# A change to a kernel

A Trainium2 kernel in raw Bass. Each change is traced through the code before it is run; then its result is given, and at the end why.

## The inputs

From the reference program:

~~~python
kernel_name = 'mk_vit_tower_cls_d1_tok_img1024_r4_d450f7'
~~~

The reference program's inputs, by name, type and shape:

~~~text
x: float32 [128, 3, 224, 224]
cls_tok: float32 [1, 1, 256]
L0_tok_W: float32 [256, 768]
L0_tok_b: float32 [256]
L0_attn_W_DQ: float32 [128, 16]
L0_attn_W_UQ: float32 [16, 128]
L0_attn_W_DKV: float32 [256, 16]
L0_attn_W_UKV: float32 [32, 256]
L0_attn_W_QR: float32 [64, 16]
L0_attn_W_KR: float32 [64, 16]
L0_attn_W_O: float32 [16, 16]
L0_attn_q_norm_w: float32 [16]
L0_attn_k_norm_w: float32 [16]
L0_ffn_cn_w1: float32 [256, 256]
L0_ffn_cn_b1: float32 [256]
L0_ffn_cn_w2: float32 [256, 128]
L0_ffn_cn_b2: float32 [128]
L0_ffn_cn_w3: float32 [128, 64]
L0_ffn_cn_b3: float32 [64]
L0_ffn_cn_w4: float32 [64, 1]
L0_ffn_cn_b4: float32 [1]
L0_ffn_gc_w1: float32 [256, 128]
L0_ffn_gc_b1: float32 [128]
L0_ffn_gc_w2: float32 [128, 64]
L0_ffn_gc_b2: float32 [64]
L0_ffn_gc_w3: float32 [64, 1]
L0_ffn_gc_b3: float32 [1]
L0_ffn_adaptive_range: float32 [1]
~~~

## The kernel

This version passes the check below. Parts that the changes do not touch are left out, as marked.

~~~python
from contextlib import ExitStack
import concourse.bass as bass
from concourse import mybir
F32 = mybir.dt.float32
BF16 = mybir.dt.bfloat16
F32R = mybir.dt.float32r
ALU = mybir.AluOpType
ACT = mybir.ActivationFunctionType
AX = mybir.AxisListType
P = 128
D = 256
FT = D // P
H = 16
HD = D // H
SLOT = 32
# ... lines 16 to 22 left out
def build(nc, a, out):
    B, _, KT, NP = a["x"].shape
    T = NP + 1
    TS = [P, T - P]
    T1 = TS[1]
    TE = T + T % 2
    E1 = TE - P
    DL = a["wdq"].shape[0]
    NR = a["wqr"].shape[0]
    F1, F2, F3 = a["cn_w1"].shape[1], a["cn_w2"].shape[1], a["cn_w3"].shape[1]
    G1, G2 = a["gc_w1"].shape[1], a["gc_w2"].shape[1]
    N2 = 2 * T
    h1_dram = nc.dram_tensor("h1_scratch", (B, T, D), F32, kind="Internal").ap()
    mx_dram = nc.dram_tensor("mx_scratch", (2, H, T), F32, kind="Internal").ap()
    ctx = ExitStack()
    with ctx:
        def sb(name, shape, dt=F32):
            return ctx.enter_context(nc.sbuf_tensor(name, shape, dt))
        def sem(name):
# ... lines 42 to 48 stand in the diff
        ident = sb("ident", [P, P])
        ident_b = sb("ident_b", [P, P], BF16)
        ident_r = sb("ident_r", [P, P], F32R)
        mask0 = sb("mask0", [P, 4, P], BF16)
        mask1 = sb("mask1", [P, 2, E1], BF16)
        rms_eps = sb("rms_eps", [P, 1])
        power = sb("power", [P, 2 * H])
        wdq = sb("wdq", [DL, HD])
        wuqT = sb("wuqT", [DL, HD])
        wdkv = sb("wdkv", [P, 2, HD])
        wukvT = sb("wukvT", [P, 2, 2 * HD])
        wqr = sb("wqr", [NR, HD])
        wkr = sb("wkr", [NR, HD])
        woT = sb("woT", [HD, HD])
        a_v = sb("a_v", [HD, HD])
        small = sb("small", [HD, 4, HD])
        cn_w1 = sb("cn_w1", [P, FT, F1])
# ... lines 66 to 68 left out
        cn_w4r = sb("cn_w4r", [F3, P])
        cn_b1 = sb("cn_b1", [P, F1 // P])
        cn_b2 = sb("cn_b2", [F2, 1])
        cn_b3 = sb("cn_b3", [F3, 1])
        cn_b4 = sb("cn_b4", [P, 2])
        gc_w1 = sb("gc_w1", [P, FT, G1])
        gc_w2 = sb("gc_w2", [G1, G2])
        gc_w3 = sb("gc_w3", [G2, 1])
        gc_w3r = sb("gc_w3r", [G2, P])
        gc_b1 = sb("gc_b1", [G1, 1])
        gc_b2 = sb("gc_b2", [G2, 1])
        gc_b3 = sb("gc_b3", [P, 2])
        ar = sb("ar", [P, 1])
        sign = sb("sign", [P, 1])
# ... lines 83 to 89 stand in the diff
        mv = sb("mv", [P, 2, 2])
        ve = sb("ve", [P, 2, 1])
        rstd = sb("rstd", [P, 2, 1])
        hn = sb("hn", [P, 2, D])
        hnT = sb("hnT", [P, FT, T])
        qkv = sb("qkv", [P, 4, 2, 4, H, HD + 1])
        sq = sb("sq", [P, 2, 2, H, HD])
        ss = sb("ss", [P, 2, 2 * H])
        ls = sb("ls", [P, 2, 2 * H])
        rs = sb("rs", [P, 2, 2 * H])
        xh = sb("xh", [P, 2, 2 * H])
        y2 = sb("y2", [P, 2, 2 * H])
        rms = sb("rms", [P, 2, 2 * H])
        mx = sb("mx", [P, 2, H])
        p0 = sb("p0", [P, 4, 4, T])
        p1 = sb("p1", [P, 4, 4, T1])
        ctxT = sb("ctxT", [P, HG, T])
        rden = sb("rden", [P, 2, H])
        att = sb("att", [P, 2, D])
        mv2 = sb("mv2", [P, 2, 4, 2])
        with ExitStack() as first:
# ... lines 111 to 118 left out
            mxT = sb0("mxT", [H, T], F32R)
        hl = sb("hl", [P, 2, 2, 2, D])
        hk = sb("hk", [P, 2, 2, 2, D])
        st2 = sb("st2", [P, 2, 4, 6])
        ve2 = sb("ve2", [P, 2, 4])
        rstd2 = sb("rstd2", [P, 2, 4])
        hn2 = sb("hn2", [P, 2, 4, D])
        X = sb("X", [P, 2, 3, FT, N2])
        gsum = sb("gsum", [P, 2, FT, 2])
        ga1 = sb("ga1", [G1, 2, 2])
        ga2 = sb("ga2", [G2, 2, 2])
        gth = sb("gth", [P, 2, 2])
        alpha = sb("alpha", [P, 2, 2])
        a1 = sb("a1", [P, 2, F1 // P, N2])
        a2 = sb("a2", [F2, 2, N2])
        a3 = sb("a3", [F3, 2, N2])
        th = sb("th", [P, 2, N2])
        base = sb("base", [P, 2, FT, N2])
        u0 = sb("u0", [P, 2, N2])
        u1 = sb("u1", [P, 2, N2])
        SETS = ((0, 1, 2), (3, 4, 5))
        SBANK = (6, 7, 0, 1, 2, 3, 0, 1, 2, 3, 0, 1)
        W = (6, 7)
        KB, QB = (3, 4, 0, 5), (1, 2, 3, 4)
        HB = (4, 5)
        PB = ((4, 6), (7, 5))
        MB, CB = 0, (1, 2)
        s_w = sem("weights_loaded")
        s_blk = sem("qkv_blocks_loaded")
        s_cp = sem("pool_constants")
        s_cv = sem("dve_constants")
        s_k2 = sem("k2_spare_cleared")
        s_pw = sem("weight_products_ready")
# ... lines 152 to 158 stand in the diff
        ve_done = sem("ve_done")
        rstd_done = sem("rstd_done")
        hn_ready = sem("hn_ready")
        hnT_done = sem("hnT_transposed")
        hnT_ready = sem("hnT_ready")
        qkv_done = sem("qkv_done")
        qkv_ready = sem("qkv_ready")
        sq_ready = sem("sq_ready")
        ss_ready = sem("ss_ready")
        ls_ready = sem("log_ready")
        rs_ready = sem("rs_ready")
        xh_ready = sem("xh_ready")
        y2_ready = sem("y2_ready")
# ... lines 172 to 189 left out
        s_max = sem("scores_max")
# ... lines 191 to 207 left out
            two("bn2"), two("mv2"), two("ve2"), two("rstd2"), two("hn2"))
        x_done, x_ready, gsum_ready = two("x_transposed"), two("x_ready"), two("gsum_ready")
        g_done, g_ready, alpha_ready = two("g_done"), two("g_ready"), two("alpha_ready")
        l_done, l_ready = two("layer_done"), two("layer_ready")
        base_ready, u0_ready, u1_ready = two("base_ready"), two("u0_ready"), two("u1_ready")
        x0_new, x1_new = two("x0_new"), two("x1_new")
        y_done, y_ready = two("y_transposed"), two("y_ready")
        PAIRS = B // 4
        def pairs(eng, body):
            for i in range(PAIRS):
                body(i, i > 0, i < PAIRS - 1)
        def state(cyc):
            return 2 - cyc % 2 if cyc else 0
# ... lines 221 to 228 stand in the diff
            (wqr[:], a["wqr"]), (wkr[:], a["wkr"]), (woT[:], a["woT"]),
            (cn_w1[:], a["cn_w1"].rearrange("(t p) m -> p t m", p=P)),
            (cn_w2[:], a["cn_w2"].rearrange("(t p) m -> p t m", p=P)),
            (cn_w3[:], a["cn_w3"]), (cn_w4[:], a["cn_w4"]),
            (cn_b1[:], a["cn_b1"]),
            (cn_b2[:], a["cn_b2"].rearrange("(p o) -> p o", o=1)),
            (cn_b3[:], a["cn_b3"].rearrange("(p o) -> p o", o=1)),
            (cn_b4[:, 0:1], a["cn_b4"].partition_broadcast(P)),
            (gc_w1[:], a["gc_w1"].rearrange("(t p) m -> p t m", p=P)),
            (gc_w2[:], a["gc_w2"]), (gc_w3[:], a["gc_w3"]),
            (gc_b1[:], a["gc_b1"].rearrange("(p o) -> p o", o=1)),
            (gc_b2[:], a["gc_b2"].rearrange("(p o) -> p o", o=1)),
# ... lines 241 to 250 stand in the diff
        def later(m, n):
            return not isinstance(m, int) or m >= n
        @block.sync
# ... lines 254 to 263 stand in the diff
                sp.wait_ge(h1_ready, m * 2 + 2)
                sp.dma_start(h1_dram[m, P:T, :], h1[0:T1, par, 1, :]).then_inc(h1_stored[par], 16)
            load_x(0, 0)
            load_x(1, 1)
            sp.wait_ge(s_cv, 1)
            sp.wait_ge(s_pwc, 5)
            for n in range(8):
                sp.dma_start(w_qkv[HD * n:HD * n + HD, :, n, :], small[:, :, :]).then_inc(s_blk, 16)
            sp.wait_ge(s_cv, N_CV)
            def pad(dst, src, pairs_, s):
                for c in range(2):
                    rows = slice(c * P // 2, c * P // 2 + P // 2)
                    sp.dma_start(dst[rows, c, pairs_, :].bitcast(F32), src[rows, pairs_, :].bitcast(F32)).then_inc(s, 16)
            def max_rows(m):
                sp.wait_ge(mxT_ready, m + 1)
                sp.dma_start(mx_dram[m % 2], mxT[:].bitcast(F32)).then_inc(mx_stored, 16)
                sp.wait_ge(mx_stored, m * 16 + 16)
                sp.wait_ge(qZ_loaded, m * 32 + 32)
                for c in range(2):
                    row = c * P // 2 + 3 * HD
                    sp.dma_start(qZ[row:row + 1, c, :, 0:T].bitcast(F32),
                                 mx_dram[m % 2:m % 2 + 1, c:H:2, :]).then_inc(mx_loaded, 16)
            def step(n, r):
                par = 1 - r % 2
                if there(n - 2):
                    max_rows(n - 2)
                if there(n - 3):
                    store_h1(n - 3, par)
                if there(n - 1):
                    for half in range(2):
                        sp.wait_ge(kT_ready, n * 4 + 2 * half - 2)
                        pad(kZ, kT[:, par], slice(4 * half, 4 * half + 4), kZ_loaded[half])
                    if there(n - 2):
                        sp.wait_ge(t_done, n * 12 - 12)
# ... lines 298 to 306 stand in the diff
            def load2(dst, i, c, s):
                for t in range(2):
                    src = h1_dram[:, t * P:t * P + TS[t], :].rearrange("(g n) p d -> g p n d", n=2)
                    sp.dma_start(dst[0:TS[t], c, t, :, :], src[i * 2 + c]).then_inc(s[c], 16)
            for c in range(2):
                load2(hl, 0, c, hl_loaded)
                load2(hk, 0, c, hk_loaded)
            def store_out(i, c):
                for t in range(2):
                    sp.wait_ge(y_ready[c], i * 2 + t + 1)
                    dst = out[:, t * P:t * P + TS[t], :].rearrange("(g n) p d -> g p n d", n=2)
                    sp.dma_start(dst[i * 2 + c], hk[0:TS[t], c, t, :, :]).then_inc(out_stored[c], 16)
            def next_hl(i):
                for c in range(2):
                    sp.wait_ge(hn2_ready[c], i * 4)
                    load2(hl, i, c, hl_loaded)
            def store_and_next_hk(i):
                for c in range(2):
                    store_out(i, c)
                    sp.wait_ge(out_stored[c], i * 32 + 32)
# ... lines 327 to 335 left out
            for c in range(2):
                sp.wait_ge(out_stored[c], 32 * PAIRS)
        @block.gpsimd
        def _(pool):
            g = nc.gpsimd
            g.memset(ident[:], 0.0).then_inc(s_cp, 1)
# ... lines 342 to 346 left out
            for par in range(2):
                g.memset(ve[:, par, :], 0.0).then_inc(h1_stored[par], 1)
            pool.wait_ge(s_cp, 6)
            g.affine_select(out=ident[:], in_=ident[:], compare_op=ALU.not_equal, fill=1.0, base=0,
# ... lines 351 to 359 left out
            def norm(m, t):
                M = TS[t]
                n = m * 2 + t + 1
                wait(mv_ready, n)
                g.tensor_scalar(ve[:M, t, :], mv[:M, t, 1:2], LN_EPS, None, ALU.add).then_inc(ve_done, 1)
                pool.wait_ge(ve_done, n)
                g.tensor_tensor(rstd[:M, t, :], ve[:M, t, :], power[:M, 0:1], ALU.pow).then_inc(rstd_done, 1)
            def select(m, i):
                wait(e_done, m * 12 + 3 * i + 2)
                v = p0[:, i, :, 0:P]
                g.affine_select(out=v, in_=v, compare_op=ALU.is_ge, fill=0.0, base=0,
                                pattern=[[0, HG], [1, P]], channel_multiplier=-1).then_inc(m_done, 1)
                wait(e_done, m * 12 + 3 * i + 3)
                v = p1[:T1, i, :, :]
                g.affine_select(out=v, in_=v, compare_op=ALU.is_ge, fill=0.0, base=0,
                                pattern=[[0, HG], [1, T1]], channel_multiplier=-1).then_inc(m_done, 1)
            def k_weighted(m, r, t):
                M = TS[t]
# ... lines 378 to 383 left out
                g.tensor_tensor(k, k, qkv[:M, r, t, R, :, 0:HD], ALU.add).then_inc(k_ready, 1)
            def q_low_part(m, r, t):
                M = TS[t]
                wait(q_high, m * 2 + t + 1)
                g.tensor_tensor(q2[:M, t, :, 1, :], qkv[:M, r, t, Q, :, 0:HD], q2[:M, t, :, 0, :].bitcast(F32),
                                ALU.subtract).then_inc(q2_ready, 1)
            def residual(m, r):
                for t in range(2):
                    M = TS[t]
                    pool.wait_ge(att_ready, m * 2 + t + 1)
                    if later(m, 2):
                        pool.wait_ge(h1_stored[r % 2], m * 16 - 16 * (r % 2) + 1)
                    g.tensor_tensor(h1[:M, r % 2, t, :], h[:M, r, t, :], att[:M, t, :], ALU.add)\
                     .then_inc(h1_ready, 1)
# ... lines 398 to 415 stand in the diff
                    q_low_part(n, r, 1)
            pool.wait_ge(s_cv, N_CV)
            pool.wait_ge(s_w, N_W)
            images(pool, step)
            def norm2(i, c):
                wait(mv2_ready[c], i * 4 + 4)
                g.tensor_scalar(ve2[:, c, :], mv2[:, c, :, 1], LN_EPS, None, ALU.add).then_inc(ve2_done[c], 1)
                pool.wait_ge(ve2_done[c], i + 1)
                g.tensor_tensor(rstd2[:, c, :], ve2[:, c, :], power[:, 0:4], ALU.pow).then_inc(rstd2_done[c], 1)
            for i in range(PAIRS):
                for c in range(2):
                    norm2(i, c)
        @block.scalar
        def _(act):
# ... lines 430 to 432 left out
            def exps(m, i):
                b0, b1, b2 = SETS[i % 2]
                for jj in range(2):
                    act.wait_ge(t_done, m * 12 + 3 * i + jj + 1)
                    s.activation(p0[:, i, 2 * jj:2 * jj + 2, :],
                                 ps[:, (b0, b1)[jj], 0:2 * TE].rearrange("p (a b) -> p a b", b=TE)[:, :, 0:T],
# ... lines 439 to 442 left out
            def hnT_copy(m, t):
                act.wait_ge(hnT_done, m * 2 + t + 1)
                a, b = t * P, t * P + TS[t]
                copy(hnT[:, :, a:b], ps[:, HB[t], 0:N2].rearrange("p (f n) -> p f n", f=FT)[:, :, a:b])\
                    .then_inc(hnT_ready, 1)
            def qkv_copy(m, r, t, g):
                M = TS[t]
                bank = ps[:M, PB[t][g], :]
                act.wait_ge(qkv_done, m * 4 + 2 * t + g + 1)
                s.activation(sq[:M, t].rearrange("p s (f g h) d -> p g (s f) (h d)", f=FT, g=2)[:, g],
                             bank[:, 0:D].rearrange("p (a e) -> p a e", a=4), ACT.Square).then_inc(sq_ready, 1)
                copy(qkv[:M, r, t, :, :, 0:HD].rearrange("p s (f g h) d -> p g (s f) h d", f=FT, g=2)[:, g],
                     bank.rearrange("p (a h d) -> p a h d", a=8, d=HD)).then_inc(qkv_ready, 1)
# ... lines 456 to 460 left out
            def q_high_part(m, r, t):
                M = TS[t]
# ... lines 463 to 465 left out
            def ctx_copy(m, jj, done):
                act.wait_ge(pv_done, m * 2 + jj + 1)
                copy(ctxT[:, 2 * jj:2 * jj + 2, :], ps[:, W[jj], 0:N2].rearrange("p (a b) -> p a b", b=T))\
                    .then_inc(done, 1)
            def kT_copy(m, par, b):
                act.wait_ge(qk_transposed, m * 8 + b + 1)
                copy(kT[:, par, 2 * b:2 * b + 2, :], ps[:, KB[b], 0:2 * TE].rearrange("p (a b) -> p a b", b=TE))\
# ... lines 473 to 514 left out
            act.wait_ge(s_cv, N_CV)
            act.wait_ge(s_cp, 10)
            images(act, step)
            def x_copy(i, c):
                for f in range(FT):
                    act.wait_ge(x_done[c], i * 2 + f + 1)
                    copy(X[:, c, 0, f, :], ps[:, 4 * c + f, 0:N2]).then_inc(x_ready[c], 1)
            def gnet(i, c, l):
                act.wait_ge(g_done[c], i * 3 + l + 1)
                if l == 0:
                    s.activation(ga1[:, c, :], ps[:G1, 4 * c + 3, 0:2], ACT.Gelu, bias=gc_b1[:, 0:1],
                                 scale=1.0 / T).then_inc(g_ready[c], 1)
                elif l == 1:
# ... lines 528 to 532 left out
            def layer(i, c, cyc, l):
# ... lines 534 to 539 left out
                elif l == 1:
# ... lines 541 to 543 left out
                elif l == 2:
# ... lines 545 to 575 left out
                        x_copy(i + 1, 1)
                    if last:
                        gnet(i + 1, 0, 2)
                        gnet(i + 1, 1, 1)
            for c in range(2):
                x_copy(0, c)
            for l in range(3):
                for c in range(2):
                    gnet(0, c, l)
            pairs(act, pass2)
            layer(PAIRS - 1, 1, CYCLES - 1, 2)
            layer(PAIRS - 1, 1, CYCLES - 1, 3)
        @block.vector
        def _(dve):
# ... lines 590 to 596 stand in the diff
            v.memset(ss[:], 1.0).then_inc(s_cv, 1)
            v.memset(k2[:, :, :, 0:3, :].bitcast(F32), 0.0).then_inc(s_cv, 1)
            v.memset(k2[:, :, :, 3, :].bitcast(F32), 0.0).then_inc(s_k2, 1)
            dve.wait_ge(s_k2, 1)
            v.memset(k2[:, :, :, 3, 0:1].bitcast(F32), 1.0).then_inc(s_cv, 1)
            for b in W:
                v.memset(ps[:, b, :], 0.0).then_inc(s_cv, 1)
# ... lines 604 to 611 stand in the diff
            v.tensor_copy(ident_b[:], ident[:]).then_inc(s_cv, 1)
            v.tensor_copy(ident_r[:], ident[:]).then_inc(s_cv, 1)
            v.tensor_copy(cn_w4r[:], cn_w4[:, 0:1].to_broadcast([F3, P]))
            v.tensor_copy(gc_w3r[:], gc_w3[:, 0:1].to_broadcast([G2, P]))
            v.tensor_scalar(cn_b4[:, 1:2], cn_b4[:, 0:1], 0.5, None, ALU.mult)
            v.tensor_scalar(gc_b3[:, 1:2], gc_b3[:, 0:1], 0.5, None, ALU.mult)
            v.tensor_scalar(c_tf[:], sign[:], ar[:, 0:1], 0.3, ALU.mult, ALU.mult).then_inc(s_cv, 1)
            v.tensor_scalar(c_gf[:], sign[:], ar[:, 0:1], 0.7, ALU.mult, ALU.mult).then_inc(s_cv, 1)
            v.tensor_scalar(c_base[:], sign[:], 0.1, None, ALU.mult).then_inc(s_cv, 1)
            dve.wait_ge(s_pw, 4)
            v.tensor_copy(small[:, Q, :], ps[:HD, 0, 0:HD]).then_inc(s_pwc, 1)
            v.tensor_copy(small[:, K, :], ps[:HD, 1, 0:HD]).then_inc(s_pwc, 1)
            v.tensor_copy(a_v[:], ps[:HD, 2, 0:HD]).then_inc(s_pwc, 1)
            v.tensor_tensor(small[:, R, :], ps[:HD, 3, 0:HD], wq_row[:HD, :], ALU.mult).then_inc(s_pwc, 1)
            dve.wait_ge(s_pw, 5)
# ... lines 627 to 637 stand in the diff
                dve.wait_ge(h_ready, n)
                v.bn_stats(st[:M, t, :], h[:M, par, t, :]).then_inc(bn_done, 1)
                dve.wait_ge(bn_done, n).then_inc(dve_waits, 1)
                v.bn_aggr(mv[:M, t, :], st[:M, t, :]).then_inc(mv_ready, 1)
            def hn_apply(m, par, t):
                M = TS[t]
                dve.wait_ge(rstd_done, m * 2 + t + 1)
                v.tensor_scalar(hn[:M, t, :], h[:M, par, t, :], mv[:M, t, 0:1], rstd[:M, t, :],
                                ALU.subtract, ALU.mult).then_inc(hn_ready, 1)
            def mxT_copy(m):
                dve.wait_ge(mx_transposed, m + 1)
                if m:
                    dve.wait_ge(mx_stored, m * 16)
                v.tensor_copy(mxT[:], ps[:H, MB, 0:T]).then_inc(mxT_ready, 1)
            def rms_sum(m, t):
                M = TS[t]
                dve.wait_ge(sq_ready, m * 4 + 2 * t + 2)
                v.tensor_reduce(ss[:M, t, :], sq[:M, t].rearrange("p s h d -> p (s h) d"), AX.X, ALU.add)\
                 .then_inc(ss_ready, 1)
            def rms_small(m):
                dve.wait_ge(ss_ready, m * 2 + 2)
                v.tensor_scalar(xh[:], ss[:], -0.5 / HD, -0.5 * RMS_EPS, ALU.mult, ALU.add).then_inc(xh_ready, 1)
# ... lines 660 to 665 left out
                v.scalar_tensor_tensor(rms[:], y2[:], 1.5, rs[:], ALU.add, ALU.mult).then_inc(rms_ready, 1)
            def rms_mul(m, r_, t):
                M = TS[t]
# ... lines 669 to 672 left out
            def k_sum(m, r, t):
                M = TS[t]
# ... lines 675 to 684 left out
            def attend(m):
                for t in range(2):
                    M = TS[t]
# ... lines 688 to 696 left out
            def maxima(m, i):
                n = m * 12 + 3 * i
                b0, b1, b2 = SBANK[3 * i:3 * i + 3]
                dve.wait_ge(s_done, n + 1)
                v.tensor_reduce(mx[:, 0, 4 * i:4 * i + 4], ps[:, b0, :].rearrange("p (a b) -> p a b", b=P),
                                AX.X, ALU.max, negate=True).then_inc(s_max, 1)
                for jj, b in enumerate((b1, b2)):
                    dve.wait_ge(s_done, n + 2 + jj)
                    v.tensor_reduce(mx[:T1, 1, 4 * i + 2 * jj:4 * i + 2 * jj + 2],
                                    ps[:T1, b, 0:2 * TE].rearrange("p (a b) -> p a b", b=TE),
                                    AX.X, ALU.max, negate=True).then_inc(s_max, 1)
            def step(n, r):
                xr = (r + 1) % 4
                if there(n):
                    rms_sum(n, 0)
# ... lines 712 to 732 stand in the diff
                    k_sum(n, r, 0)
                if there(n - 1):
                    maxima(n - 1, 2)
                if there(n):
                    k_sum(n, r, 1)
                if there(n - 1):
                    maxima(n - 1, 3)
                    mxT_copy(n - 1)
            images(dve, step)
            def stats2(i, c):
                dve.wait_ge(hl_loaded[c], i * 32 + 32)
                for k in range(4):
                    t, n = divmod(k, 2)
                    v.bn_stats(st2[:TS[t], c, k, :], hl[:TS[t], c, t, n, :]).then_inc(bn2_done[c], 1)
                dve.wait_ge(bn2_done[c], i * 4 + 4).then_inc(dve_waits, 1)
                for k in range(4):
                    M = TS[k // 2]
                    v.bn_aggr(mv2[:M, c, k, :], st2[:M, c, k, :]).then_inc(mv2_ready[c], 1)
            def apply2(i, c, first):
# ... lines 752 to 754 left out
                for k in range(4):
                    t, n = divmod(k, 2)
                    M = TS[t]
                    v.tensor_scalar(hn2[:M, c, k, :], hl[:M, c, t, n, :], mv2[:M, c, k, 0:1],
                                    rstd2[:M, c, k:k + 1], ALU.subtract, ALU.mult).then_inc(hn2_ready[c], 1)
            def gsums(i, c):
                dve.wait_ge(x_ready[c], i * 2 + 2)
                v.tensor_reduce(gsum[:, c, :, :], X[:, c, 0, :, :].rearrange("p f (n t) -> p (f n) t", t=T), AX.X,
                                ALU.add).then_inc(gsum_ready[c], 1)
            def alphas(i, c):
                dve.wait_ge(g_ready[c], i * 3 + 3)
                v.tensor_scalar(alpha[:, c, :], gth[:, c, :], c_gf[:, 0:1], c_base[:, 0:1], ALU.mult, ALU.add)\
                 .then_inc(alpha_ready[c], 1)
            def update(i, c, cyc, first):
# ... lines 769 to 771 left out
                for f, op in ((0, ALU.add), (1, ALU.subtract)):
                    for im in range(2):
                        cols = slice(im * T, im * T + T)
# ... lines 775 to 784 left out
                v.tensor_tensor(new[:, 0, :], base[:, c, 0, :], u0[:, c, :], ALU.add).then_inc(x0_new[c], 1)
# ... lines 786 to 790 left out
            def finish(i, c):
                dve.wait_ge(hk_loaded[c], i * 32 + 32)
                for t in range(2):
                    M = TS[t]
                    dve.wait_ge(y_done[c], i * 2 + t + 1)
                    y = hk[:M, c, t, :, :]
                    v.tensor_tensor(y, y, ps[:M, 4 * c + 2 + t, :].rearrange("p (n d) -> p n d", n=2), ALU.add)\
# ... lines 798 to 834 left out
        def _(pe):
            t_ = nc.tensor
            pe.wait_ge(s_w, N_W)
            t_.matmul(ps[:HD, 0, 0:HD], wdq[:], wuqT[:], start=True, stop=True).then_inc(s_pw, 1)
            for c in range(2):
                mm = t_.matmul(ps[:HD, 1, 0:HD], wdkv[:, c, :], wukvT[:, c, 0:HD], start=c == 0, stop=c == 1)
            mm.then_inc(s_pw, 1)
            for c in range(2):
                mm = t_.matmul(ps[:HD, 2, 0:HD], wukvT[:, c, HD:2 * HD], wdkv[:, c, :], start=c == 0, stop=c == 1)
            mm.then_inc(s_pw, 1)
            t_.matmul(ps[:HD, 3, 0:HD], wkr[:], wqr[:], start=True, stop=True).then_inc(s_pw, 1)
            pe.wait_ge(s_pwc, 3)
            t_.matmul(ps[:HD, 4, 0:HD], a_v[:], woT[:], start=True, stop=True).then_inc(s_pw, 1)
# ... lines 848 to 860 stand in the diff
                    mm = t_.transpose(ps[:H, MB, t * P:t * P + M], mx[:M, t, :], ident[:M, :M])
                mm.then_inc(mx_transposed, 1)
            def hn_transpose(m, t):
                M = TS[t]
                pe.wait_ge(hn_ready, m * 2 + t + 1)
                for f in range(FT):
                    mm = t_.transpose(ps[:, HB[t], f * T + t * P:f * T + t * P + M],
                                      hn[:M, t, f * P:f * P + P], ident[:M, :M])
                mm.then_inc(hnT_done, 1)
            def project(m, t):
                M = TS[t]
                for f in range(FT):
                    for g in range(2):
                        rows = slice(g * P // 2, g * P // 2 + P // 2)
                        bank = ps[:M, PB[t][g], :].rearrange("p (s f e) -> p f s e", s=4, f=FT)
                        mm = t_.matmul(bank[:, f], hnT[rows, f, t * P:t * P + M],
                                       w_qkv[rows, :, 4 * g:4 * g + 4, :].rearrange("p s h d -> p s (h d)"),
                                       start=True, stop=True)
                        if f == FT - 1:
                            mm.then_inc(qkv_done, 1)
            def scoresT(m, par, i):
                n = m * 12 + 3 * i
                b0, b1, b2 = SETS[i % 2]
                def products(b, x_, j, keys, queries, last):
                    M, N = keys.stop - keys.start, queries.stop - queries.start
                    mm = t_.matmul(ps[:M, b, x_ * 2 * N:x_ * 2 * N + 2 * N].rearrange("p (a b) -> p a b", b=N),
                                   kT[:, par, j, keys], qZ[:, :, j, queries], start=x_ == 0, stop=last)
                    if last:
                        mm.then_inc(t_done, 1)
                first = [(b, 0, 2 * i + x_, slice(0, P), slice(0, TE)) for x_, b in enumerate((b0, b1))]
                second = [(b2, x_, 2 * i + x_, slice(P, T), slice(P, TE)) for x_ in range(2)]
# ... lines 892 to 901 left out
            def pv(m, r, jj):
                pe.wait_ge(m_done, m * 8 + 4 * jj + 4)
                for j2 in range(2):
                    j = 2 * jj + j2
                    for i in range(4):
                        t_.matmul(ps[SLOT * i:SLOT * i + HD + 1, W[jj], j2 * T:j2 * T + T],
                                  qkv[:, r, 0, V, 4 * j + i, :], p0[:, j, i, :], start=True, stop=False,
                                  tile_position=(0, SLOT * i))
                    for i in range(4):
                        mm = t_.matmul(ps[SLOT * i:SLOT * i + HD + 1, W[jj], j2 * T + P:j2 * T + T],
                                       qkv[:T1, r, 1, V, 4 * j + i, :], p1[:T1, j, i, :], start=False, stop=True,
                                       tile_position=(0, SLOT * i))
                mm.then_inc(pv_done, 1)
            def qk_transpose(x2, banks, b):
                for j2 in range(2):
                    h = 2 * (2 * b + j2)
                    for t in range(2):
                        M = (P, E1)[t]
                        mm = t_.transpose(ps[:, banks[b], j2 * TE + t * P:j2 * TE + t * P + M].bitcast(F32R),
                                          x2[:M, t, h:h + 2, :, :].rearrange("p h s d -> p (h s d)"),
                                          ident_r[:M, :M])
                mm.then_inc(qk_transposed, 1)
            def ctx_transpose(m, t):
                M = TS[t]
                for j in range(4):
                    mm = t_.transpose(ps[:M, CB[t], j * P:j * P + P], ctxT[:, j, t * P:t * P + M], ident[:, :])
                mm.then_inc(ctx_transposed, 1)
            def scores(m, i):
# ... lines 930 to 937 stand in the diff
                        pe.wait_ge(s_max, m * 12 + use - 3)
                    if u == 0:
                        for x_ in range(2):
                            j = 2 * i + x_
                            t_.matmul(ps[:, b, x_ * 2 * P:x_ * 2 * P + 2 * P].rearrange("p (a b) -> p a b", b=P),
                                      qT[:, j, 0:P], kZ[:, :, j, 0:P], start=x_ == 0, stop=False)
                        t_.matmul(ps[:, b, :], ident_b[:], mask0[:].rearrange("p a b -> p (a b)"),
                                  start=False, stop=True).then_inc(s_done, 1)
                    else:
                        j = 2 * i + u - 1
                        bank = ps[:T1, b, 0:2 * TE].rearrange("p (a b) -> p a b", b=TE)
                        t_.matmul(bank, qT[:, j, P:T], kZ[:, :, j, :], start=True, stop=False)
# ... lines 950 to 965 stand in the diff
                    if there(n):
                        pe.wait_ge(qkv_ready, n * 4 + 1)
                    qk_transpose(k2, KB, 1)
                embed_part(0, 0)
                if there(m):
                    if there(o):
                        pe.wait_ge(mxT_ready, n - 1)
                    qk_transpose(k2, KB, 2)
                    if there(n):
                        pe.wait_ge(qkv_ready, n * 4 + 4)
                    qk_transpose(k2, KB, 3)
                elif there(n):
                    pe.wait_ge(qkv_ready, n * 4 + 4)
                embed_part(0, 1)
# ... lines 980 to 985 left out
                embed_part(0, 2)
# ... lines 987 to 991 left out
                embed_part(1, 0)
# ... lines 993 to 998 left out
                embed_part(1, 1)
# ... lines 1000 to 1002 left out
                    scoresT(o, r % 2, 1)
                embed_part(1, 2)
                if there(o):
                    scoresT(o, r % 2, 2)
                    scoresT(o, r % 2, 3)
                if there(m):
                    pe.wait_ge(qT_ready, n * 4)
                    pe.wait_ge(kZ_loaded[0], n * 32)
                    scores(m, 0)
                    scores(m, 1)
                if there(o):
                    pe.wait_ge(e_done, n * 12 - 12)
                if there(x):
                    hn_transpose(x, 0)
# ... lines 1017 to 1032 stand in the diff
                    scores(m, 2)
# ... lines 1034 to 1039 stand in the diff
                    project(x, 0)
                if there(m):
                    scores(m, 3)
                if there(x):
                    pe.wait_ge(hnT_ready, x * 2 + 2)
                    if there(o):
                        pe.wait_ge(ctx1_ready, n - 1)
                    project(x, 1)
                if there(m):
                    pe.wait_ge(s_max, n * 12)
                    mx_transpose(m)
                if there(o):
                    pe.wait_ge(ctx0_ready, n - 1)
                    pe.wait_ge(ctx1_ready, n - 1)
# ... lines 1054 to 1056 left out
            def x_transpose(i, c):
                pe.wait_ge(hn2_ready[c], i * 4 + 4)
                for f in range(FT):
                    for k in range(4):
                        t, n = divmod(k, 2)
                        M = TS[t]
                        mm = t_.transpose(ps[:, 4 * c + f, n * T + t * P:n * T + t * P + M],
                                          hn2[:M, c, k, f * P:f * P + P], ident[:M, :M])
                    mm.then_inc(x_done[c], 1)
            def gnet(i, c, l):
                b = 4 * c + 3
                if l == 0:
                    pe.wait_ge(gsum_ready[c], i + 1)
                    for f in range(FT):
                        mm = t_.matmul(ps[:G1, b, 0:2], gc_w1[:, f, :], gsum[:, c, f, :], start=f == 0,
                                       stop=f == FT - 1)
                else:
                    pe.wait_ge(g_ready[c], i * 3 + l)
                    mm = t_.matmul(ps[:G2, b, 0:2], gc_w2[:], ga1[:, c, :], start=True, stop=True) if l == 1 else \
                        t_.matmul(ps[:, b, 0:2], gc_w3r[:], ga2[:, c, :], start=True, stop=True)
                mm.then_inc(g_done[c], 1)
            def layer(i, c, cyc, l, prev=True, nxt=True):
                n = (i * CYCLES + cyc) * 5
                last = cyc == CYCLES - 1
                if l == 0:
                    if last and nxt:
                        pe.wait_ge(x_ready[c], i * 2 + 4)
                    for f in range(FT):
                        if cyc:
                            pe.wait_ge((x0_new, x1_new)[f][c], i * CYCLES + cyc)
                        elif f == 0:
                            pe.wait_ge(x_ready[c], i * 2 + 2)
                        for mt in range(2):
                            mm = t_.matmul(ps[:, 4 * c + mt, 0:N2], cn_w1[:, f, mt * P:mt * P + P],
                                           X[:, c, state(cyc), f, :], start=f == 0, stop=f == FT - 1)
                            if f == FT - 1:
                                mm.then_inc(l_done[c], 1)
                elif l == 1:
                    if cyc == 0 and prev:
                        pe.wait_ge(y_ready[c], i * 2)
                    for f in range(2):
                        pe.wait_ge(l_ready[c], n + f + 1)
                        mm = t_.matmul(ps[:, 4 * c + 2, 0:N2], cn_w2[:, f, :], a1[:, c, f, :], start=f == 0, stop=f == 1)
                    mm.then_inc(l_done[c], 1)
                elif l == 2:
                    pe.wait_ge(l_ready[c], n + 3)
                    pe.wait_ge(g_ready[c], i * 3 + 6 if last and nxt and c else i * 3 + 4 if last and nxt else i * 3 + 3)
                    t_.matmul(ps[:F3, 4 * c + 3, 0:N2], cn_w3[:], a2[:, c, :], start=True, stop=True)\
                      .then_inc(l_done[c], 1)
                else:
                    pe.wait_ge(l_ready[c], n + 4)
                    t_.matmul(ps[:, 4 * c + 2, 0:N2], cn_w4r[:], a3[:, c, :], start=True, stop=True)\
                      .then_inc(l_done[c], 1)
            def y_transpose(i, c, nxt):
# ... lines 1111 to 1114 left out
                for t in range(2):
                    M = TS[t]
                    for n in range(2):
                        for f in range(FT):
                            mm = t_.transpose(ps[:M, 4 * c + 2 + t, n * D + f * P:n * D + f * P + P],
                                              X[:, c, state(CYCLES), f, n * T + t * P:n * T + t * P + M], ident[:, :])
                    mm.then_inc(y_done[c], 1)
# ... lines 1122 to 1161 left out
            y_transpose(PAIRS - 1, 1, False)
def kernel(**inputs):
    import numpy as np
    import concourse.bacc as bacc
    from concourse.bass_utils import run_bass_kernel_spmd
    def lay(name, prefix="L0_"):
        return np.asarray(inputs[prefix + name])
    x = np.asarray(inputs["x"])
    B, C, Hh, Ww = x.shape
    S = 16
    gh, gw = Hh // S, Ww // S
    KT = C * S * S // P
    patches = x.reshape(B, C, gh, S, gw, S).transpose(0, 1, 3, 5, 2, 4).reshape(B, KT, P, gh * gw)
# ... lines 1175 to 1183 stand in the diff
        "wqr": lay("attn_W_QR"), "wkr": lay("attn_W_KR"), "woT": lay("attn_W_O").T,
        "wq": lay("attn_q_norm_w"), "wk": lay("attn_k_norm_w"), "ar": lay("ffn_adaptive_range"),
    }
    for n in ("cn_w1", "cn_b1", "cn_w2", "cn_b2", "cn_w3", "cn_b3", "cn_w4", "cn_b4",
              "gc_w1", "gc_b1", "gc_w2", "gc_b2", "gc_w3", "gc_b3"):
        arrays[n] = lay("ffn_" + n)
    arrays["cn_b1"] = arrays["cn_b1"].reshape(-1, P).T
    nc = bacc.Bacc("TRN2", target_bir_lowering=False, num_devices=1)
    feeds, aps = {}, {}
    for n, arr in arrays.items():
        arr = np.ascontiguousarray(arr)
        feeds[f"in_{n}"] = arr
        aps[n] = nc.dram_tensor(f"in_{n}", arr.shape, mybir.dt.from_np(arr.dtype), kind="ExternalInput").ap()
    shape = (B, gh * gw + 1, D)
# ... lines 1198 to 1201 left out
~~~

## The check

Each version is built for the chip and then run in the instruction-level simulator with its race detector on. The run must end, and the outputs must be finite and agree with the reference within bounds. A version can fail by a data race, a semaphore race, a deadlock, NaN or inf, wrong values, a read of memory that it has not written, or a refusal by the build. The simulator fills memory that was never written with NaN and refuses most reads of bytes that still belong to an earlier tile. The race detector takes semaphore waits and drains, with what follows from them, as order. Queue order serves between TensorE's matmuls and transposes, except in the row-tile case below; on another engine it does not order a compute instruction's write after an earlier compute instruction's read, whatever the distance. It also counts as data races, when nothing orders them, two engines on one PSUM bank and 32-partition quadrant, reads included; two matmuls from different row tiles of one tiling mode into one bank and quadrant; and two Pool instructions in which different Q7 cores both read or both write the same 16 partitions, the cores being counted from each operand's start partition. A wait on an engine's compute instruction covers its earlier compute instructions. Most reads of SBUF or PSUM bytes last written under another tensor's name are refused, padding included.

## Change 1, to the kernel above

~~~diff
--- before.py
+++ after.py
@@ -42,7 +42,8 @@
             return ctx.enter_context(nc.semaphore(name))
         ps = ctx.enter_context(nc.psum_tensor("ps", [P, 8, 512], F32))
         w_tok = sb("w_tok", [P, KT, D])
-        tok_add = sb("tok_add", [P, 2, D])
+        tok_bT = sb("tok_bT", [P, FT])
+        clsT = sb("clsT", [P, FT])
         w_qkv = sb("w_qkv", [P, 4, 8, HD])
         wk_row = sb("wk_row", [P, HD])
         wq_row = sb("wq_row", [P, HD])
@@ -83,7 +84,8 @@
         c_tf = sb("c_tf", [P, 1])
         c_gf = sb("c_gf", [P, 1])
         c_base = sb("c_base", [P, 1])
-        xb = sb("xb", [P, 2, KT, T])
+        xb = sb("xb", [P, 2, KT, NP])
+        hT = sb("hT", [P, 2, FT, T])
         h = sb("h", [P, 4, 2, D])
         h1 = sb("h1", [P, 2, 2, D])
         st = sb("st", [P, 2, 6])
@@ -152,7 +154,9 @@
         s_pwc = sem("weight_products_copied")
         x_loaded = [sem("x_loaded0"), sem("x_loaded1")]
         h1_stored = [sem("h1_stored0"), sem("h1_stored1")]
-        tok_done = sem("tok_done")
+        tok_done = sem("tokT_done")
+        hT_ready = sem("hT_ready")
+        h_transposed = sem("h_transposed")
         h_ready = sem("h_ready")
         bn_done = sem("bn_done")
         mv_ready = sem("mv_ready")
@@ -221,8 +225,8 @@
         block = ctx.enter_context(nc.Block())
         small_w = [
             (w_tok[:], a["w_tok"]),
-            (tok_add[:, 0, :], a["tok_b"].partition_broadcast(P)),
-            (tok_add[:, 1, :], a["tok_b"].partition_broadcast(P)),
+            (tok_bT[:], a["tok_bT"]),
+            (clsT[:], a["clsT"]),
             (wk_row[:], a["wk"].partition_broadcast(P)),
             (wq_row[:], a["wq"].partition_broadcast(P)),
             (wdq[:], a["wdq"]), (wuqT[:], a["wuqT"]), (wdkv[:], a["wdkv"]), (wukvT[:], a["wukvT"]),
@@ -241,10 +245,10 @@
             (gc_b3[:, 0:1], a["gc_b3"].partition_broadcast(P)),
             (ar[:], a["ar"].partition_broadcast(P)),
         ]
-        N_CV = 20
-        N_W = 16 * (len(small_w) + 1)
+        N_CV = 21
+        N_W = 16 * len(small_w)
         def images(eng, step):
-            for n in range(-1, B + 3):
+            for n in range(-2, B + 3):
                 step(n, n % 4)
         def there(m):
             return not isinstance(m, int) or 0 <= m < B
@@ -254,10 +258,8 @@
         def _(sp):
             for dst, src in small_w:
                 sp.dma_start(dst, src).then_inc(s_w, 16)
-            sp.wait_ge(s_w, N_W - 16)
-            sp.dma_start(tok_add[0:1, 0, :], a["cls"]).then_inc(s_w, 16)
             def load_x(m, par):
-                sp.dma_start(xb[:, par, :, 1:T], a["x"][m]).then_inc(x_loaded[par], 16)
+                sp.dma_start(xb[:, par, :, :], a["x"][m]).then_inc(x_loaded[par], 16)
             def store_h1(m, par):
                 sp.wait_ge(h1_ready, m * 2 + 1)
                 sp.dma_start(h1_dram[m, 0:P, :], h1[:, par, 0, :]).then_inc(h1_stored[par], 16)
@@ -298,9 +300,9 @@
                     else:
                         sp.wait_ge(qT_ready, n * 4)
                     pad(qZ, qT, slice(0, H // 2), qZ_loaded)
-                if there(n + 3):
-                    sp.wait_ge(tok_done, n * 2 + 4)
-                    load_x(n + 3, par)
+                if there(n + 4) and n >= -2:
+                    sp.wait_ge(tok_done, n * 2 + 6)
+                    load_x(n + 4, r % 2)
             images(sp, step)
             for par in range(2):
                 sp.wait_ge(h1_stored[par], 16 * B + 1)
@@ -398,18 +400,14 @@
             def step(n, r):
                 if there(n - 3):
                     residual(n - 3, (r + 1) % 4)
+                if there(n + 1):
+                    norm(n + 1, 0)
+                    norm(n + 1, 1)
                 if there(n):
                     k_weighted(n, r, 0)
-                if there(n + 1):
-                    norm(n + 1, 0)
                 if there(n - 2):
-                    select(n - 2, 0)
-                    select(n - 2, 1)
-                if there(n + 1):
-                    norm(n + 1, 1)
-                if there(n - 2):
-                    select(n - 2, 2)
-                    select(n - 2, 3)
+                    for i in range(4):
+                        select(n - 2, i)
                 if there(n):
                     k_weighted(n, r, 1)
                     q_low_part(n, r, 0)
@@ -590,7 +588,6 @@
             v = nc.vector
             v.memset(w_qkv[:], 0.0).then_inc(s_cv, 1)
             v.memset(qkv[:], 0.0).then_inc(s_cv, 1)
-            v.memset(xb[:, :, :, 0:1], 0.0).then_inc(s_cv, 1)
             v.memset(qZ[:].bitcast(F32), 0.0).then_inc(s_cv, 1)
             v.memset(kZ[:].bitcast(F32), 0.0).then_inc(s_cv, 1)
             v.memset(q2[:].bitcast(F32), 0.0).then_inc(s_cv, 1)
@@ -604,8 +601,10 @@
             dve.wait_ge(s_cv, 2)
             v.memset(qkv[:, :, :, V, :, HD:HD + 1].rearrange("p a t h o -> p (a t) h o"), 1.0).then_inc(s_cv, 1)
             dve.wait_ge(s_w, N_W)
+            for b in range(2):
+                v.tensor_copy(hT[:, b, :, 0], clsT[:]).then_inc(s_cv, 1)
             v.tensor_scalar(wq_row[:], wq_row[:], float(HD) ** -0.5, None, ALU.mult).then_inc(s_cv, 1)
-            dve.wait_ge(s_cv, 13)
+            dve.wait_ge(s_cv, 14)
             v.tensor_tensor(wk_row[:], wk_row[:], wq_row[:], ALU.mult).then_inc(s_cv, 1)
             dve.wait_ge(s_cp, 10)
             v.memset(mv2[:], 1.0).then_inc(s_cv, 1)
@@ -627,11 +626,16 @@
             v.tensor_copy(small[:, V, :], ps[:HD, 4, 0:HD]).then_inc(s_pwc, 1)
             def embed(m, par, t):
                 M = TS[t]
-                dve.wait_ge(tok_done, m * 2 + t + 1)
+                dve.wait_ge(h_transposed, m * 2 + 2)
                 if later(m, 4):
                     dve.wait_ge(h1_ready, m * 2 + t - 7)
-                v.tensor_tensor(h[:M, par, t, :], ps[:M, W[t], 0:D], tok_add[:M, t, :], ALU.add)\
-                 .then_inc(h_ready, 1)
+                v.tensor_copy(h[:M, par, t, :], ps[:M, W[1], t * D:t * D + D]).then_inc(h_ready, 1)
+            def embed_copy(m, buf, ft):
+                dve.wait_ge(tok_done, m * 2 + ft + 1)
+                if m >= 2:
+                    dve.wait_ge(h_transposed, m * 2 - 2)
+                v.tensor_scalar(hT[:, buf, ft, 1:T], ps[:, W[ft], 0:NP], tok_bT[:, ft:ft + 1], None,
+                                ALU.add).then_inc(hT_ready, 1)
             def stats(m, par, t):
                 M = TS[t]
                 n = m * 2 + t + 1
@@ -712,21 +716,27 @@
                     rms_sum(n, 1)
                 if there(n - 3):
                     attend(n - 3)
+                if there(n + 1):
+                    embed(n + 1, xr, 0)
+                    embed(n + 1, xr, 1)
                 if there(n):
                     rms_small(n)
+                if there(n + 1):
+                    stats(n + 1, xr, 0)
+                    stats(n + 1, xr, 1)
+                if there(n):
                     rms_mul(n, r, 0)
                     rms_mul(n, r, 1)
                 if there(n + 1):
-                    embed(n + 1, xr, 0)
-                    stats(n + 1, xr, 0)
+                    hn_apply(n + 1, xr, 0)
+                if there(n + 2):
+                    embed_copy(n + 2, r % 2, 0)
                 if there(n + 1):
-                    hn_apply(n + 1, xr, 0)
-                    embed(n + 1, xr, 1)
-                    stats(n + 1, xr, 1)
+                    hn_apply(n + 1, xr, 1)
+                if there(n + 2):
+                    embed_copy(n + 2, r % 2, 1)
                 if there(n - 1):
                     maxima(n - 1, 0)
-                if there(n + 1):
-                    hn_apply(n + 1, xr, 1)
                 if there(n - 1):
                     maxima(n - 1, 1)
                 if there(n):
@@ -848,13 +858,20 @@
             pe.wait_ge(s_cv, N_CV)
             pe.wait_ge(s_pwc, 5)
             pe.wait_ge(s_cp, 10)
-            def tok(m, par, t, ks):
-                M = TS[t]
+            def tok(m, par, ft, ks):
                 for k in ks:
-                    mm = t_.matmul(ps[:M, W[t], 0:D], xb[:, par, k, t * P:t * P + M], w_tok[:, k, :],
+                    mm = t_.matmul(ps[:, W[ft], 0:NP], w_tok[:, k, ft * P:ft * P + P], xb[:, par, k, :],
                                    start=k == 0, stop=k == KT - 1)
                 if KT - 1 in ks:
                     mm.then_inc(tok_done, 1)
+            def h_transpose(m, buf):
+                pe.wait_ge(hT_ready, m * 2 + 2)
+                for t in range(2):
+                    M = TS[t]
+                    for ft in range(FT):
+                        mm = t_.transpose(ps[:M, W[1], t * D + ft * P:t * D + ft * P + P],
+                                          hT[:, buf, ft, t * P:t * P + M], ident[:, :])
+                    mm.then_inc(h_transposed, 1)
             def mx_transpose(m):
                 for t in range(2):
                     M = TS[t]
@@ -930,8 +947,10 @@
                 for u in range(3):
                     use = 3 * i + u
                     b = SBANK[use]
-                    if use < 2 and there(m + 2):
-                        pe.wait_ge(h_ready, m * 2 + 5 + use)
+                    if use < 2 and there(m + 3):
+                        pe.wait_ge(hT_ready, m * 2 + 7 + use)
+                    elif use == 1 and there(m + 2):
+                        pe.wait_ge(h_ready, m * 2 + 6)
                     elif 2 <= use < 6 and there(m - 1):
                         pe.wait_ge(e_done, m * 12 + use - 7)
                     elif use >= 6:
@@ -950,16 +969,21 @@
                         t_.matmul(bank[:, :, P:TE], ident_b[:T1, :T1], mask1[:T1], start=False, stop=True)\
                           .then_inc(s_done, 1)
             def step(n, r):
-                m, o, x = n - 1, n - 2, n + 1
-                xpar = 1 - r % 2
-                def embed_part(t, part):
-                    if there(x):
-                        if part == 0:
-                            if t == 0:
-                                pe.wait_ge(x_loaded[xpar], x * 8 + 16 - 8 * xpar)
+                m, o, x, y = n - 1, n - 2, n + 1, n + 2
+                ypar = r % 2
+                def embed_part(ft, part):
+                    if there(y):
+                        if part == 0 and ft == 0:
+                            pe.wait_ge(x_loaded[ypar], y * 8 + 16 - 8 * ypar)
                             if there(n):
-                                pe.wait_ge(qkv_ready, n * 4 + 2 + t)
-                        tok(x, xpar, t, (2 * part, 2 * part + 1))
+                                pe.wait_ge(qkv_ready, n * 4 + 2)
+                        elif part == 0 and there(x):
+                            pe.wait_ge(h_ready, x * 2 + 2)
+                        tok(y, ypar, ft, (2 * part, 2 * part + 1))
+                if there(x):
+                    if there(n):
+                        pe.wait_ge(qkv_ready, n * 4 + 3)
+                    h_transpose(x, 1 - r % 2)
                 if there(m):
                     pe.wait_ge(k2_ready, n * 2)
                     qk_transpose(k2, KB, 0)
@@ -1017,16 +1041,12 @@
                 if there(o):
                     if there(m):
                         pe.wait_ge(s_max, n * 12 - 11)
-                    elif there(x):
-                        pe.wait_ge(h_ready, x * 2 + 1)
                     pv(o, (r + 2) % 4, 0)
                 if there(x):
                     hn_transpose(x, 1)
                 if there(o):
                     if there(m):
                         pe.wait_ge(s_max, n * 12 - 10)
-                    elif there(x):
-                        pe.wait_ge(h_ready, x * 2 + 2)
                     pv(o, (r + 2) % 4, 1)
                 if there(m):
                     pe.wait_ge(kZ_loaded[1], n * 32)
@@ -1034,6 +1054,8 @@
                 if there(x):
                     if isinstance(n, int) and n == -1:
                         pe.wait_ge(s_blk, 128)
+                    if there(y) and not there(m):
+                        pe.wait_ge(hT_ready, y * 2 + 2)
                     pe.wait_ge(hnT_ready, x * 2 + 1)
                     if there(o):
                         pe.wait_ge(ctx0_ready, n - 1)
@@ -1175,9 +1197,9 @@
     w = lay("tok_W")
     arrays = {
         "x": patches.transpose(0, 2, 1, 3),
-        "cls": np.asarray(inputs["cls_tok"]).reshape(1, D),
+        "clsT": np.asarray(inputs["cls_tok"]).reshape(-1, P).T,
         "w_tok": w.T.reshape(KT, P, D).transpose(1, 0, 2),
-        "tok_b": lay("tok_b"),
+        "tok_bT": lay("tok_b").reshape(-1, P).T,
         "wdq": lay("attn_W_DQ"), "wuqT": lay("attn_W_UQ").T,
         "wdkv": lay("attn_W_DKV").reshape(2, P, HD).transpose(1, 0, 2),
         "wukvT": lay("attn_W_UKV").T.reshape(2, P, 2 * HD).transpose(1, 0, 2),
~~~

### Trace

1. The diff, in order.
 - Hunk 1: `tok_add` becomes `tok_bT` and `clsT`, each [P, FT].
 - Hunk 2: `xb` loses its class column; `hT` [P, 2, FT, T] is new.
 - Hunk 3: `hT_ready` and `h_transposed` are new semaphores.
 - Hunks 4-6: weight loads, `N_CV` 21, `N_W`, images from -2, and `load_x` without the cls DMA.
 - Hunk 7: sync prefetches image n+4.
 - Hunk 8: Pool runs both `norm` calls before `k_weighted` and `select`.
 - Hunks 9-10: the DVE constants.
 - Hunks 11-12: `embed` copies from bank 7, `embed_copy` fills `hT`, and the DVE step is reordered.
 - Hunks 13-17: PE `tok` is transposed, `h_transpose` is new, and the bank waits in `scores`, `embed_part`, `pv` and before `project` change.
 - Hunk 18: host layout of `clsT` and `tok_bT`.

2. Constants. The `s_cv` increments now run: w_qkv 1, qkv 2, qZ 3, kZ 4, q2 5, ss 6, k2 7, k2 ones 8, the W banks 9 and 10, qkv ones 11, two `hT` columns 12 and 13, wq_row 14. `dve.wait_ge(s_cv, 14)` therefore covers wq_row. Then come wk_row 15, mv2 16, ident_b 17, ident_r 18, c_tf 19, c_gf 20 and c_base 21, which equals `N_CV`. The wait at 2 still covers the qkv memset, and sync's wait at 1 the w_qkv memset. `small_w` keeps its length, and its one later DMA is gone, so `N_W = 16 * len(small_w)` is the full total.

3. Layout. `reshape(-1, P).T` puts feature ft*128+p at [p, ft], which matches `w_tok[:, k, ft*P:ft*P+P]` as the stationary operand. The product is [128 features, NP]. `hT[..., 1:T]` takes tokens plus `tok_bT[:, ft:ft+1]`, and column 0 takes `clsT`. The class token formerly replaced tok_b in row 0, and its xb column was zero, so the value is the same. The transposes put feature block ft at `t*D + ft*P`, and `embed` reads `t*D:t*D+D`. Two times 256 fp32 is exactly one 2 KiB bank.

4. Is `xb` overwritten early? At n=-2 sync waits `tok_done` ≥ 2, then loads image 2 into half 0. In general 2n+6 = 2(n+2)+2, both halves of image n+2, which has the parity of n+4. The PE wait `y*8+16-8*ypar` gives 16, 16, 32, 32 for y=0..3, one, one, two and two loads on their own semaphores. It closes.

5. `hT` halves. At n=-2, r=2, so image 0 goes to buffer 0; at n=-1, r=3, image 1 goes to buffer 1, while `h_transpose(0, 0)` reads buffer 0. Image 2 at n=0 first waits `h_transposed` ≥ 2, image 0's two increments. For a middle image m the value 2m-2 equals 2(m-2)+2. The read side waits `hT_ready` ≥ 2m+2; column 0 is under PE's `s_cv` wait. No stale or unwritten byte remains.

6. Bank 7: does each handover have a wait? Its users in a middle step are h_transpose(x), embed, tok(y,1), embed_copy, scores use 1, maxima, pv 1, ctx_copy, project(x,1) group 0 and qkv_copy.
 - Entry: `qkv_ready` ≥ 4n+3 is exactly t=1, g=0 of image n, by `m*4 + 2t + g` plus one.
 - embed waits `h_transposed` ≥ 2x+2, so PE has finished both halves before DVE reads either.
 - tok(y,1) waits `h_ready` ≥ 2x+2.
 - scores use 1 waits `hT_ready` ≥ 2m+8 = 2y+2, since y=m+3.
 - pv 1 keeps `s_max` ≥ 12n-10, and project keeps `ctx1_ready`.
 The Trainium skill warns that two engines on one bank and quadrant collide even on reads; every pair here is separated.

7. Bank 6: tok(y,0) waits `qkv_ready` ≥ 4n+2, t=0, g=1. scores use 0 waits `hT_ready` ≥ 2y+1, and pv 0 waits `s_max` ≥ 12n-11. It closes. Accumulation also holds: tok spreads its matmuls over three parts, but the transposes and scoresT between them use banks 0 to 5, and pv comes later. By the Trainium skill a `first_mm` clears only its own bank and quadrants, so the partial sums survive.

8. The first trips, where scores are absent. n=-2: tok(0) enters zeroed banks. n=-1: h_transpose(0) waits `hT_ready` ≥ 2, covering embed_copy of both banks, before tok(1). project(0) writes banks 6 and 7; the new `if there(y) and not there(m)` waits `hT_ready` ≥ 4. n=0: m=-1, so the same line waits 6. n=1: scores exist and o does not; scores(m,2) waits `s_max` ≥ 12m+3 before project, covering both maxima.

9. The last trips. n=B-2: y is absent. Use 0 on bank 6 follows h_transpose's `qkv_ready` ≥ 4n+3; use 1 takes the `elif`, `h_ready` ≥ 2m+6 = 2x+2. n=B-1: PE waits `qkv_ready` ≥ 4n+4 before scores. The removed `elif there(x)` branches in pv needed o present and m absent, which is n=B+1 with no x, so they were dead.

10. Reordered DVE and Pool. `stats(x,t)` rewrites `st` and `mv`, which hn_apply(x-1) read on the same engine. `rms_sum(n)` first waits `sq_ready` ≥ 4n+4, which follows from project, hnT_ready and hn_ready of image n=x-1. The Pool rewrite of `ve` and `rstd` follows `mv_ready`, which DVE gives after those reads. `h` is protected by `h1_ready` ≥ 2m+t-7, from residual(m-4), first in Pool's step.

11. Can the new order lock? DVE embed needs h_transpose, which needs embed_copy of the prior step and ACT's qkv copy. Pool's norms need stats, now ahead of rms_mul, and hn_apply needs those norms, now ahead of k_weighted. embed_copy(y,0) and (y,1) stand before maxima, and PE issues tok before scores. The PE wait on 4n+3 now precedes `qk_transpose(k2, KB, 0)`. Would ACT copy kT of block 0 before that qkv copy? ACT's step is left out, so this stays an unseen line.

12. Operands: `hT[:, b, :, 0]` and `clsT[:]` are both [P, 2]; the pointer scalar is [P, 1]; the transposes take fp32 data with a 128 by 128 identity. Growth is 3152 + 16 - 2048 - 48, near 1.1 KB per partition if NP is 196, which is small.

13. No fault follows from the printed lines. The riskiest new access is bank 7's double use, closed by `pe.wait_ge(h_ready, x * 2 + 2)` and the 4n+3 wait. The residual doubt is the ACT order behind that earlier wait. The forecast is a pass.

Verdict before the run: it passes the check (chance of passing: 85 in 100).

### Result

The version passed the check. It also gave the right result on a Trainium2 chip.

## Why change 1 passed

A near version failed with a data race:

~~~text
PsumBankConflict: PSUM bank conflict (core 0): DVE READ(ps) and the earlier PE WRITE(ps) both use PSUM bank 6, partitions 0-31, and nothing orders them: the earlier instruction is PE instruction #19 and engine DVE is only synchronized with PE instructions through #13.
Prior Instruction I-35807 :  PE Matmult out=[dt.float32@ps_set+3268:[[4096, 128], [1, 196]]] in=[dt.float32@xb_set+980:[[2352, 128], [1, 196]], dt.float32@w_tok_set+1408:[[1536, 128], [1, 128]]] start_tensor_calc=False stop_tensor_calc=True tile_size=(128, 128) tile_position=(0, 0)  update:S[tokT_done]++1
[cut]
~~~

From that version to this one (the hunks that bear on the fault; 2 others are left out):

~~~diff
--- before.py
+++ after.py
@@ -627,5 +627,5 @@
             def embed(m, par, t):
                 M = TS[t]
-                dve.wait_ge(h_transposed, m * 2 + t + 1)
+                dve.wait_ge(h_transposed, m * 2 + 2)
                 if later(m, 4):
                     dve.wait_ge(h1_ready, m * 2 + t - 7)
@@ -635,5 +635,5 @@
                 if m >= 2:
                     dve.wait_ge(h_transposed, m * 2 - 2)
-                v.tensor_scalar(hT[:, buf, ft, 1:T], ps[:, W[0], ft * NP:ft * NP + NP], tok_bT[:, ft:ft + 1], None,
+                v.tensor_scalar(hT[:, buf, ft, 1:T], ps[:, W[ft], 0:NP], tok_bT[:, ft:ft + 1], None,
                                 ALU.add).then_inc(hT_ready, 1)
             def stats(m, par, t):
@@ -861,5 +861,5 @@
             def tok(m, par, ft, ks):
                 for k in ks:
-                    mm = t_.matmul(ps[:, W[0], ft * NP:ft * NP + NP], w_tok[:, k, ft * P:ft * P + P], xb[:, par, k, :],
+                    mm = t_.matmul(ps[:, W[ft], 0:NP], w_tok[:, k, ft * P:ft * P + P], xb[:, par, k, :],
                                    start=k == 0, stop=k == KT - 1)
                 if KT - 1 in ks:
@@ -948,8 +948,8 @@
                     use = 3 * i + u
                     b = SBANK[use]
-                    if use == 0 and there(m + 2):
+                    if use < 2 and there(m + 3):
+                        pe.wait_ge(hT_ready, m * 2 + 7 + use)
+                    elif use == 1 and there(m + 2):
                         pe.wait_ge(h_ready, m * 2 + 6)
-                    elif use == 1 and there(m + 3):
-                        pe.wait_ge(hT_ready, m * 2 + 8)
                     elif 2 <= use < 6 and there(m - 1):
                         pe.wait_ge(e_done, m * 12 + use - 7)
@@ -978,4 +978,6 @@
                             if there(n):
                                 pe.wait_ge(qkv_ready, n * 4 + 2)
+                        elif part == 0 and there(x):
+                            pe.wait_ge(h_ready, x * 2 + 2)
                         tok(y, ypar, ft, (2 * part, 2 * part + 1))
                 if there(x):
@@ -1051,4 +1055,6 @@
                     if isinstance(n, int) and n == -1:
                         pe.wait_ge(s_blk, 128)
+                    if there(y) and not there(m):
+                        pe.wait_ge(hT_ready, y * 2 + 2)
                     pe.wait_ge(hnT_ready, x * 2 + 1)
                     if there(o):
~~~

The tightest place is the overlap of token halves: `embed_copy(m, buf, 0)` starts once `tok_done` reaches m*2+1, while PE may still be computing the second half. `ps[:, W[ft], 0:NP]`, in both `tok` and `embed_copy`, keeps this legal: DVE reads bank 6 while PE writes bank 7.

The near version wrote both halves to `ps[:, W[0], ft * NP:ft * NP + NP]`. The message's PE output at 3268 is 6*512 + 196: bank 6, second half. Inputs 980 = 5*196 and 1408 = 5*256 + 128 mark k=5, ft=1 in xb half 0, and the instruction increments `tokT_done`. The DVE read is likely `embed_copy` for ft=0, whose wait needs only the first half's increment. Columns are disjoint, yet the message counts bank and partitions; the PSUM page states the same rule.

Using two banks adds handovers on bank 7, which also holds the transposed h. `pe.wait_ge(h_ready, x * 2 + 2)` holds the second half back until DVE has copied h out, and `embed` waits for `m * 2 + 2`, both transposed halves. `pe.wait_ge(hT_ready, m * 2 + 7 + use)` and, where no scores run, `pe.wait_ge(hT_ready, y * 2 + 2)` keep later writers off both banks.

The trace in hindsight. The forecast was right. Steps 6 and 7 decided it with the handovers of banks 7 and 6. They did not spell out that tok(y,1) may run during `embed_copy(y,0)` and is harmless only because `W[ft]` separates the banks, which is the near version's fault.

Step 10 is false in "rewrites `st` and `mv`, which hn_apply(x-1) read": `hn_apply` reads `mv`, and `st` is read by `v.bn_aggr`, whose `mv_ready` leads through Pool's `rstd_done` to `hn_apply`, so the rewrite is still ordered.

Step 11 rested on the left-out ACT step; the run ended, which settles the doubt about a lock. The message's 196 confirms the size that step 12 assumed.

To carry over. When a matmul result is split into halves that another engine drains one by one, check that the halves lie in different PSUM banks or 32-partition quadrants, or that a wait orders the drain of one half and the writes of the other; disjoint columns of one bank and quadrant do not separate the engines.
